# A change to a kernel

A Trainium2 kernel in raw Bass. Each change is traced through the code before it is run; then its result is given, and at the end why.

## The inputs

From the reference program:

~~~python
kernel_name = 'mk_flamingo_gated_d2_seqx_r4_b6da94'
~~~

The reference program's inputs, by name, type and shape:

~~~text
x: float32 [4, 512, 512]
ctx_2048: float32 [4, 512, 512]
mask_BxSxS2_ff0: float32 [4, 512, 512]
g_xattn: float32 [2]
g_ffn: float32 [2]
L0_ffn_w_r: float32 [512]
L0_ffn_b_r: float32 []
L0_ffn_w1: float32 [512, 2048]
L0_ffn_b1: float32 [2048]
L0_ffn_w2: float32 [2048, 512]
L0_ffn_b2: float32 [512]
L1_xattn_wq: float32 [512, 512]
L1_xattn_bq: float32 [512]
L1_xattn_wk: float32 [512, 512]
L1_xattn_bk: float32 [512]
L1_xattn_wv: float32 [512, 512]
L1_xattn_bv: float32 [512]
L1_xattn_wo: float32 [512, 512]
L1_xattn_bo: float32 [512]
L1_ffn_W1: float32 [2048, 512]
L1_ffn_W2: float32 [512, 2048]
~~~

## The kernel

This version passes the check below. Parts that the changes do not touch are left out, as marked.

~~~python
from contextlib import ExitStack
import concourse.bass as bass
from concourse import mybir
F32 = mybir.dt.float32
BF16 = mybir.dt.bfloat16
I32 = mybir.dt.int32
F32R = mybir.dt.float32r
FP8 = mybir.dt.float8e4
ALU = mybir.AluOpType
ACT = mybir.ActivationFunctionType
AX = mybir.AxisListType
P = 128
LN_EPS = 1e-5
W8_EPS = 1e-8
BIT_EPS = 1e-5
QMAX = 127.0
ROUND = 1.5 * 2.0 ** 23
# ... lines 18 to 20 left out
def rows(ap, b):
    return ap[b].rearrange("(t p) c -> p t c", p=P)
class Link:
    def __init__(self, eng, semaphore, per, b):
        self.eng, self.sem, self.per, self.b, self.count = eng, semaphore, per, b, 0
    def wait(self):
        self.eng.wait_ge(self.sem, self.b * self.per + self.count)
    def __call__(self, ins):
        ins.then_inc(self.sem, 1)
        self.count += 1
        self.wait()
# ... lines 32 to 35 left out
def layer_norm_root(dve, link, stats, mv, var, rstd, nr_a, nr_b):
    link.wait()
# ... lines 38 to 41 left out
    link.wait()
# ... lines 43 to 46 left out
    for _ in range(NEWTON_STEPS):
        link(dve.scalar_tensor_tensor(nr_a[:, :], rstd[:, :], -0.5, rstd[:, :], ALU.mult, ALU.mult))
        link(dve.tensor_tensor(nr_b[:, :], nr_a[:, :], var[:, :], ALU.mult))
        link(dve.scalar_tensor_tensor(rstd[:, :], nr_b[:, :], 1.5, rstd[:, :], ALU.add, ALU.mult))
class Shared:
    pass
def gated_decoder(
    nc: bass.Bass, x, ctx_in, mask, g_xattn, g_ffn, w_r, b_r, w1, b1, w2, b2,
    wq, bq, wk, bk, wv, bv, wo, bo, bw1, bw2, x_mid, out,
# ... lines 56 to 72 stand in the diff
    CT_ = C // P
    FT = DF // P
    PAIRS = FT // 2
    KEEP = S // 2
    JT = KEEP // P
    SIG_SCALE = float(S) ** -0.5
    assert B == CT_
    ident, ident_b, ones, gates, psum = sh.ident, sh.ident_b, sh.ones, sh.gates, sh.psum
    gate_x0, gate_f0 = gates[:, 0:1], gates[:, 2:3]
    with ExitStack() as ctx:
        def sb(name, shape, dt=F32):
            return ctx.enter_context(nc.sbuf_tensor(name, shape, dt))
        def region(name, nbytes):
            sb(name, [P, nbytes // 4])
            return nc.sbuf_base - nbytes
        def at(name, shape, dt, offset):
            return nc.alloc_sbuf_tensor_at(name, shape, dt, offset=offset)
# ... lines 90 to 95 stand in the diff
        sig_at = region("sig_at", 16 * K)
        rank_at = region("rank_at", 6 * K)
        slot = sb("slot", [P, KEEP])
        earlier = sb("earlier", [P, T, S], BF16)
        w_r_row = sb("w_r_row", [P, C])
        b_r_col = sb("b_r_col", [P, 1])
        b1_col = sb("b1_col", [P, FT])
        b2_row = sb("b2_row", [P, C])
        w1_hi = sb("w1_hi", [P, CT_, DF], F32R)
# ... lines 105 to 114 stand in the diff
        rstd = sb("rstd", [P, T])
        nr_a = sb("nr_a", [P, T])
        nr_b = sb("nr_b", [P, T])
        c_in = at("c_in", [P, T, C], F32, w2_at)
        c_hi = at("c_hi", [P, T, C], F32R, w2_at + 8 * K)
        c_lo = at("c_lo", [P, T, C], F32R, w2_at + 16 * K)
# ... lines 121 to 149 left out
        x_loaded = sem("x_loaded")
# ... lines 151 to 156 left out
        xn_lo_ready = sem("xn_lo_ready")
# ... lines 158 to 172 left out
        xsel_psum = sem("xsel_psum")
# ... lines 174 to 180 left out
        osel_ready = sem("osel_ready")
        osel_hi_ready = sem("osel_hi_ready")
        osel_lo_ready = sem("osel_lo_ready")
# ... lines 184 to 189 stand in the diff
        with nc.Block() as block:
            @block.gpsimd
            def _(pool):
                pool.dma_start(w1_raw[:, 0, :], w1[0:P, :]).then_inc(w1_loaded, 16)
                pool.memset(ident[:, :], 0.0).then_inc(pool_const, 1)
                pool.memset(ident_b[:, :], 0.0).then_inc(pool_const, 1)
                pool.memset(ones[:, :], 1.0).then_inc(pool_const, 1)
# ... lines 197 to 202 left out
                pool.affine_select(out=earlier[:, :, :], in_=earlier[:, :, :], compare_op=ALU.is_gt, fill=0.0, base=0,
                                   pattern=[[P, T], [-1, S]], channel_multiplier=1).then_inc(pool_const, 1)
                pool.tensor_copy(slot[:, :], slot_i[:, :]).then_inc(pool_const, 1)
                def batch(b, more):
# ... lines 207 to 211 left out
                    if more:
                        pool.dma_start(w1_raw[:, b + 1, :], w1[(b + 1) * P:(b + 2) * P, :]).then_inc(w1_loaded, 16)
# ... lines 214 to 218 left out
            def _(sp):
                sp.dma_start(xres[:, 0, :, :], rows(x, 0)).then_inc(x_loaded, 16)
                sp.dma_start(c_in[:, :, :], rows(ctx_in, 0)).then_inc(c_loaded, 16)
                def next_inputs(b):
                    sp.wait_ge(xn_ready, b * T + T)
                    sp.dma_start(xres[:, b + 1, :, :], rows(x, b + 1)).then_inc(x_loaded, 16)
                    sp.wait_ge(ctxT_psum, b * CT_ + CT_)
                    sp.wait_ge(c_lo_ready, b * T + T)
                    sp.dma_start(c_in[:, :, :], rows(ctx_in, b + 1)).then_inc(c_loaded, 16)
                with sp.Fori(0, B - 1) as b:
# ... lines 229 to 238 stand in the diff
                act.dma_start(gates[:, 2:4], g_ffn.partition_broadcast(P)).then_inc(gates_loaded, 16)
                act.dma_start(w_r_row[:, :], w_r.partition_broadcast(P)).then_inc(consts_loaded, 16)
                act.dma_start(b_r_col[:, :], b_r.partition_broadcast(P)).then_inc(consts_loaded, 16)
                act.dma_start(b2_row[:, :], b2.partition_broadcast(P)).then_inc(consts_loaded, 16)
                act.dma_start(b1_col[:, :], b1.rearrange("(f p) -> p f", p=P),
# ... lines 244 to 246 left out
                def context_highs(b):
                    act.wait_ge(c_loaded, b * 16 + 16)
                    for t in range(T):
                        act.copy(c_hi[:, t, :], c_in[:, t, :]).then_inc(c_hi_ready, 1)
                def normed_highs(n):
                    for t in range(T):
                        act.wait_ge(xn_ready, n * T + t + 1)
                        act.copy(xn_hi[:, t, :], xn[:, t, :]).then_inc(xn_hi_ready, 1)
                def sigmoid(b, n):
                    act.wait_ge(sig_psum, b * CT_ + n + 1)
                    act.activation(sig[:, n, :], psum[n][:, :], ACT.Sigmoid, scale=SIG_SCALE).then_inc(sig_ready, 1)
                    act.wait_ge(sig_ready, b * CT_ + n + 1)
                    act.copy(sig_hi[:, n, :], sig[:, n, :]).then_inc(sig_hi_ready, 1)
                def cross_attend(b, more):
                    sigmoid(b, 0)
                    for c in range(CT_):
                        act.wait_ge(ctxT_psum, b * CT_ + c + 1)
                        act.copy(ctxT_hi[:, c, :], psum[4 + c][:, :]).then_inc(ctxT_hi_ready, 1)
# ... lines 265 to 425 left out
            def _(dve):
# ... lines 427 to 475 left out
                def route(link, b):
                    token_stats(link, b)
                    normed(link, b)
                    for t in range(T):
                        dve.wait_ge(xn_ready, (b + B) * T + t + 1)
                        link(dve.tensor_tensor_reduce(rank_a[:, :], xn[:, t, :], w_r_row[:, :], 1.0, 0.0, ALU.mult, ALU.add,
                                                      score[:, t:t + 1]))
                    dve.tensor_scalar(score_b[:, :], score[:, :], b_r_col[:, 0:1], None, ALU.add).then_inc(score_ready, 1)
                    normed_lows(b + B)
                def assign_slots(link, b):
                    dve.wait_ge(score_row_ready, b + 1)
                    dve.wait_ge(score_ready, b + 1)
                    for t in range(T):
                        link(dve.scalar_tensor_tensor(rank_a[:, :], score_row[:, :], score_b[:, t:t + 1], earlier[:, t, :],
                                                      ALU.is_equal, ALU.mult))
                        link(dve.scalar_tensor_tensor(rank_b[:, :], score_row[:, :], score_b[:, t:t + 1], rank_a[:, :],
                                                      ALU.is_gt, ALU.add, accum_out=rank[:, t:t + 1]))
                        dve.tensor_scalar(onehot[:, t, :], slot[:, :], rank[:, t:t + 1], None,
                                          ALU.is_equal).then_inc(onehot_ready, 1)
                def gathered_highs(b):
# ... lines 496 to 501 stand in the diff
                        route(link, b + 1)
                        dve.wait_ge(onehotT_psum, b * JT + JT)
# ... lines 504 to 509 stand in the diff
                    for j in range(JT):
                        dve.wait_ge(osel_hi_ready, b * JT + j + 1)
                        dve.tensor_tensor(osel_lo[:, j, :], osel[:, j, :], osel_hi[:, j, :].bitcast(F32),
                                          ALU.subtract).then_inc(osel_lo_ready, 1)
                    for t in range(T):
                        dve.wait_ge(ffn_psum, b * T + t + 1)
                        dve.scalar_tensor_tensor(xres[:, b, t, :], psum[4 + t][:, :], gate_f0, xres[:, b, t, :],
                                                 ALU.mult, ALU.add).then_inc(x2_ready, 1)
# ... lines 518 to 521 left out
                residual(B - 1)
                assign_slots(link, 0)
                gathered_highs(0)
# ... lines 525 to 531 stand in the diff
    CT_ = C // P
    FT = DF // P
    FQ = DF // 512
    HEADS = 16
    HD = C // HEADS
# ... lines 537 to 539 left out
    Q_SCALE = float(HD) ** -0.5
    ident, ident_b, ones, psum, psum_b = sh.ident, sh.ident_b, sh.ones, sh.psum, sh.psum_b
    gate_x1, gate_f1 = sh.gates[:, 1:2], sh.gates[:, 3:4]
    with ExitStack() as ctx:
        def sb(name, shape, dt=F32):
            return ctx.enter_context(nc.sbuf_tensor(name, shape, dt))
        def region(name, nbytes):
            sb(name, [P, nbytes // 4])
            return nc.sbuf_base - nbytes
        def at(name, shape, dt, offset):
            return nc.alloc_sbuf_tensor_at(name, shape, dt, offset=offset)
# ... lines 551 to 559 stand in the diff
        bk_col = sb("bk_col", [P, CT_])
        wqT = sb("wqT", [P, CT_, C], BF16)
        woT = sb("woT", [P, CT_, C], BF16)
        wkT = sb("wkT", [P, CT_, C])
# ... lines 564 to 581 stand in the diff
        var = sb("var2", [P, T])
        rstd = sb("rstd2", [P, T])
        nr_a = sb("nr_a2", [P, T])
        nr_b = sb("nr_b2", [P, T])
        held = sb("held", [P, 16])
        amax = sb("amax", [P, T])
        scale = sb("scale", [P, T])
        inv = sb("inv", [P, T])
        gscale = sb("gscale", [P, T])
        h_unit = sb("h_unit", [P, T])
# ... lines 592 to 607 stand in the diff
        c_in = at("c_in2", [P, T, C], F32, arena + 16 * K)
        ctxT = at("ctxT2", [P, CT_, S], F32, arena + 24 * K)
        k_hi = at("k_hi", [P, CT_, S], F32R, arena)
        k_lo = at("k_lo", [P, CT_, S], F32R, arena + 8 * K)
        q_hi = at("q_hi", [P, CT_, S], F32R, arena)
        q_lo = at("q_lo", [P, CT_, S], F32R, arena + 8 * K)
# ... lines 614 to 633 stand in the diff
        chain2 = sem("chain2")
        ctxT_psum = sem("ctxT_psum2")
# ... lines 636 to 649 left out
        q_scaled = sem("q_scaled")
# ... lines 651 to 678 left out
        def unit(u):
            hg, i = divmod(u, UH)
            return hg, i // 2, 2 * (hg % 2) + i % 2
        LN_LINKS = 2 * T + 3 + 3 * NEWTON_STEPS
        Q_LINKS = LN_LINKS + T + 3 + T
        CHAIN2 = Q_LINKS + HG + 3 + T + 1 + 2 * T + LN_LINKS + T + 4 + T + 5 * T
# ... lines 685 to 701 stand in the diff
                    sp.wait_ge(k_hi_ready, b * CT_ + CT_)
                    sp.wait_ge(k_lo_ready, b * CT_ + CT_)
                    for g, part in enumerate((k_hi, k_lo, k_hi, k_lo)):
                        for r in range(HPG):
                            sp.dma_start(k4[HD * g:HD * (g + 1), r::HPG, :].bitcast(F32),
                                         part[HD * r:HD * (r + 1), :, :].bitcast(F32)).then_inc(k_stacked, 16)
                def stack_queries(b):
                    for half in range(2):
                        sp.wait_ge(q_hi_ready, b * CT_ + 2 * half + 2)
                        sp.wait_ge(q_lo_ready, b * CT_ + 2 * half + 2)
                        for g, part in enumerate((q_hi, q_hi, q_lo, q_lo)):
                            for r in range(HPG):
# ... lines 714 to 722 stand in the diff
                    sp.dma_start(x_in[:, :, :], rows(x_mid, b + 1)).then_inc(x_loaded, 16)
                    sp.wait_ge(av_psum, b * HG + HG - 1)
                    load_context(b + 1)
                    sp.wait_ge(masked_ready, b * UNITS + UNITS)
                    sp.dma_start(m_in[:, :, :], rows(mask, b + 1)).then_inc(m_loaded, 16)
                    stack_keys(b + 1)
                    stack_queries(b + 1)
                    sp.wait_ge(x_done, b * T + T + 1)
                    sp.dma_start(rows(out, b), xres[:, :, :]).then_inc(out_stored, 16)
                sp.wait_ge(x_done, B * T + 1)
                sp.dma_start(rows(out, B - 1), xres[:, :, :]).then_inc(out_stored, 16)
                sp.wait_ge(out_stored, 16 * B + 1)
            @block.scalar
            def _(act):
                act.dma_start(bv_row[:, :], bv.partition_broadcast(P)).then_inc(biases_loaded, 16)
                act.dma_start(bo_row[:, :], bo.partition_broadcast(P)).then_inc(biases_loaded, 16)
                act.dma_start(bq_col[:, :], bq.rearrange("(c p) -> p c", p=P),
# ... lines 740 to 764 stand in the diff
                        act.copy(ctxT[:, c, :], psum[c][:, :]).then_inc(ctxT_ready, 1)
                def key_highs(b, tiles):
                    for c in tiles:
                        act.wait_ge(k_psum, b * CT_ + c + 1)
                        act.activation(k_hi[:, c, :], psum[4 + c][:, :], ACT.Identity,
                                       bias=bk_col[:, c:c + 1]).then_inc(k_hi_ready, 1)
                def turned_rows(n):
                    for i in range(2):
                        act.wait_ge(qxT_psum, 2 * n + i + 1)
                        act.copy(qxT[:, 2 * i:2 * i + 2, :], psum_b[i][:, :]).then_inc(qxT_ready, 1)
                def query_scales(b):
                    act.wait_ge(sxrow_psum, b + 1)
                    act.copy(sx_row[:, :], psum[6][:, :]).then_inc(sxrow_ready, 1)
                def query_highs(b):
                    act.wait_ge(k_stacked, b * 16 * STACKS + 16 * STACKS)
                    for c in range(CT_):
                        act.wait_ge(q_scaled, b * CT_ + c + 1)
                        act.activation(q_hi[:, c, :], xn[:, c, :], ACT.Identity,
                                       bias=bq_col[:, c:c + 1]).then_inc(q_hi_ready, 1)
                def attend(b):
                    for s in range(STEPS):
                        if s < UNITS:
# ... lines 787 to 792 left out
                            act.activation(probs[:, u % 4, :], psum[u % 4][:, :], ACT.Exp, scale=-1.0,
                                           bias=neg_max[:, u:u + 1],
                                           accum_out=prob_sum[:, nt, h:h + 1]).then_inc(probs_ready, 1)
# ... lines 796 to 809 left out
                def hidden(b, t):
                    for f in range(FQ):
# ... lines 812 to 814 left out
                        act.activation(hact[:, t % 2, 512 * f:512 * f + 512], psum[2 + f][:, :], ACT.Silu,
                                       scale=h_unit[:, t:t + 1]).then_inc(h_ready, 1)
                def hidden_turned(b, t):
                    for i in range(2):
                        act.wait_ge(hqT_psum, (b * T + t) * 2 + i + 1)
                        act.copy(hqT[:, t % 2, 8 * i:8 * i + 8, :], psum_b[6 + i][:, :]).then_inc(hqT_ready, 1)
                def batch(b, more):
# ... lines 822 to 839 left out
                        turned_rows(3 * b + 3)
                        query_highs(b + 1)
# ... lines 842 to 892 stand in the diff
                            mm = pe.transpose(psum_b[c // 2][:, (c % 2) * C + t * P:(c % 2) * C + (t + 1) * P],
                                              qx[:, t, c * P:(c + 1) * P], ident_b[:, :])
# ... lines 895 to 1000 left out
                def batch(b, more):
# ... lines 1002 to 1028 left out
                    if more:
                        pe.wait_ge(hqT_ready, (b * T + 1) * 2 + 2)
                        pe.wait_ge(x_done, b * T + 2 + 1)
                        pe.wait_ge(h_ready, (b * T + T) * FQ)
                        queries(b + 1)
# ... lines 1034 to 1090 stand in the diff
                                          ALU.add).then_inc(link.sem, 1)
                        link.count += 1
                    link.wait()
                    for t in range(T):
                        dve.tensor_scalar(qx[:, t, :], xn[:, t, :], -ROUND, None, ALU.add).then_inc(qx_ready, 1)
                def normed(link, src):
                    layer_norm(dve, link, src)
                    for t in range(T):
                        dve.tensor_scalar(xn[:, t, :], src[:, t, :], mv[:, t, 0:1], rstd[:, t:t + 1],
                                          ALU.subtract, ALU.mult).then_inc(link.sem, 1)
                        link.count += 1
                    link.wait()
# ... lines 1103 to 1106 left out
                def key_lows(b, tiles):
                    for c in tiles:
                        dve.wait_ge(k_hi_ready, b * CT_ + c + 1)
                        dve.scalar_tensor_tensor(k_lo[:, c, :], psum[4 + c][:, :], bk_col[:, c:c + 1],
                                                 k_hi[:, c, :].bitcast(F32), ALU.add, ALU.subtract).then_inc(k_lo_ready, 1)
                def biased_values(b):
                    for t in range(T):
                        dve.wait_ge(v_psum, b * T + t + 1)
                        dve.tensor_tensor(vv[:, t, :], psum[4 + t][:, :], bv_row[:, :], ALU.add).then_inc(v_ready, 1)
                def query_rows(b, link):
                    dve.wait_ge(x_loaded, b * 16 + 16)
                    normed(link, x_in)
                    w8_scales(link)
                    dve.memset(held[:, 9:10], 0.0).then_inc(sx_ready, 1)
                    quantize(link)
                def query_parts(b):
                    dve.wait_ge(sxrow_ready, b + 1)
                    for c in range(CT_):
                        dve.wait_ge(q_psum, b * CT_ + c + 1)
                        dve.scalar_tensor_tensor(xn[:, c, :], psum[2 + c][:, :], swq_col[:, c:c + 1], sx_row[:, :],
                                                 ALU.mult, ALU.mult).then_inc(q_scaled, 1)
                    for c in range(CT_):
                        dve.wait_ge(q_hi_ready, b * CT_ + c + 1)
                        dve.scalar_tensor_tensor(q_lo[:, c, :], xn[:, c, :], bq_col[:, c:c + 1],
                                                 q_hi[:, c, :].bitcast(F32), ALU.add, ALU.subtract).then_inc(q_lo_ready, 1)
                def attend(b, link):
                    dve.wait_ge(m_loaded, b * 16 + 16)
                    for s in range(STEPS):
                        if s < UNITS:
# ... lines 1136 to 1141 left out
                            dve.tensor_tensor_reduce(psum[u % 4][:, :], psum[u % 4][:, :], m_in[:, nt, :], -1.0, LOWEST,
                                                     ALU.add, ALU.min, neg_max[:, u:u + 1]).then_inc(masked_ready, 1)
                        if 8 <= s < 8 + T:
                            t = s - 8
                            dve.wait_ge(out_stored, b * 16 + 1)
                            dve.scalar_tensor_tensor(xres[:, t, :], bo_row[:, :], gate_x1, x_in[:, t, :],
                                                     ALU.mult, ALU.add).then_inc(x_used, 1)
# ... lines 1149 to 1175 left out
                def hidden_rows(b, t, link):
                    dve.wait_ge(h_ready, (b * T + t + 1) * FQ)
                    link(dve.tensor_reduce(h_amax[:, t:t + 1], hact[:, t % 2, :], AX.X, ALU.max,
                                           apply_absolute_value=True))
# ... lines 1180 to 1193 left out
                def batch(b, more):
# ... lines 1195 to 1223 left out
                    if more:
                        query_rows(b + 1, link)
                    hidden_rows(b, 2, link)
                    residual(b, 1)
                    hidden_rows(b, 3, link)
                    if more:
                        query_parts(b + 1)
                    residual(b, 2)
                    residual(b, 3)
                    assert link.count == CHAIN2 + more * Q_LINKS, link.count
# ... lines 1234 to 1242 stand in the diff
_INS = ['x', 'ctx_2048', 'mask_BxSxS2_ff0', 'g_xattn', 'g_ffn', 'L0_ffn_w_r', 'L0_ffn_b_r', 'L0_ffn_w1', 'L0_ffn_b1',
        'L0_ffn_w2', 'L0_ffn_b2', 'L1_xattn_wq', 'L1_xattn_bq', 'L1_xattn_wk', 'L1_xattn_bk', 'L1_xattn_wv',
        'L1_xattn_bv', 'L1_xattn_wo', 'L1_xattn_bo', 'L1_ffn_W1', 'L1_ffn_W2']
def kernel(**inputs):
# ... lines 1247 to 1257 left out
    shape = tuple(inputs['x'].shape)
    x_mid = nc.dram_tensor("x_mid_dram", shape, _mybir.dt.float32, kind="Internal").ap()
# ... lines 1260 to 1263 left out
~~~

## The check

Each version is built for the chip and then run in the instruction-level simulator with its race detector on. The run must end, and the outputs must be finite and agree with the reference within bounds. A version can fail by a data race, a semaphore race, a deadlock, NaN or inf, wrong values, a read of memory that it has not written, or a refusal by the build. The simulator fills memory that was never written with NaN and refuses most reads of bytes that still belong to an earlier tile.

## Change 1, to the kernel above

~~~diff
--- before.py
+++ after.py
@@ -56,17 +56,22 @@
 ):
     with ExitStack() as ctx:
         sh = Shared()
+        C = x.shape[2]
         def sb(name, shape, dt=F32):
             return ctx.enter_context(nc.sbuf_tensor(name, shape, dt))
         sh.ident = sb("ident", [P, P])
         sh.ident_b = sb("ident_b", [P, P], BF16)
         sh.ones = sb("ones", [P, P])
         sh.gates = sb("gates", [P, 4])
+        sh.w_amax = sb("w_amax", [P, 2, C // P])
+        sh.w_scale = sb("w_scale", [P, 2, C // P])
+        sh.w_inv = sb("w_inv", [P, 2, C // P])
         sh.psum = [ctx.enter_context(nc.psum_tensor(f"psum{i}", [P, 512], F32)) for i in range(8)]
         sh.psum_b = [t[:, :].bitcast(BF16) for t in sh.psum]
-        layer0(nc, sh, x, ctx_in, g_xattn, g_ffn, w_r, b_r, w1, b1, w2, b2, x_mid)
-        layer1(nc, sh, x_mid, ctx_in, mask, wq, bq, wk, bk, wv, bv, wo, bo, bw1, bw2, out)
-def layer0(nc, sh, x, ctx_in, g_xattn, g_ffn, w_r, b_r, w1, b1, w2, b2, x_mid):
+        sh.front = nc.sbuf_base
+        layer0(nc, sh, x, ctx_in, g_xattn, g_ffn, w_r, b_r, w1, b1, w2, b2, wq, wk, wv, wo, x_mid)
+        layer1(nc, sh, x_mid, ctx_in, mask, bq, bk, bv, bo, bw1, bw2, out)
+def layer0(nc, sh, x, ctx_in, g_xattn, g_ffn, w_r, b_r, w1, b1, w2, b2, wq, wk, wv, wo, x_mid):
     B, S, C = x.shape
     DF = w1.shape[1]
     T = S // P
@@ -90,6 +95,12 @@
         def sem(name):
             return ctx.enter_context(nc.semaphore(name))
         K = 1024
+        xn = sb("xn", [P, T, C])
+        xres = sb("xres", [P, B, T, C])
+        xn_hi = sb("xn_hi", [P, T, C], F32R)
+        xn_lo = sb("xn_lo", [P, T, C], F32R)
+        w_in = [at(f"w_in{i}", [P, CT_, C], F32, sh.front + 8 * K * i) for i in range(4)]
+        w_whole = at("w_whole", [P, 2, CT_, C], BF16, sh.front + 40 * K)
         w1_lo_at = region("w1_lo_at", 32 * K)
         w2_at = region("w2_at", 32 * K)
         ctxT_at = region("ctxT_at", 16 * K)
@@ -105,10 +116,6 @@
         w1_raw = at("w1_raw", [P, CT_, DF], F32, w1_lo_at)
         w1_lo = at("w1_lo", [P, CT_, DF], F32R, w1_lo_at)
         w2_sb = at("w2_sb", [P, FT, C], F32, w2_at)
-        xres = sb("xres", [P, B, T, C])
-        xn = sb("xn", [P, T, C])
-        xn_hi = sb("xn_hi", [P, T, C], F32R)
-        xn_lo = sb("xn_lo", [P, T, C], F32R)
         stats = sb("stats", [P, T, 6])
         mv = sb("mv", [P, T, 2])
         var = sb("var", [P, T])
@@ -184,6 +191,8 @@
         ffn_psum = sem("ffn_psum")
         x2_ready = sem("x2_ready")
         x2_stored = sem("x2_stored")
+        w_loaded = [sem(f"w_loaded_{n}") for n in ("wv", "wq", "wo", "wk")]
+        chain_w = sem("chain_w")
         LN_LINKS = 2 * T + 3 + 3 * NEWTON_STEPS
         CHAIN_A = LN_LINKS
         CHAIN_B = LN_LINKS + 3 * T
@@ -229,10 +238,19 @@
                     next_inputs(b)
                 sp.wait_ge(sig_psum, B * CT_)
                 sp.dma_start(w2_sb[:, :, :], w2.rearrange("(f p) c -> p f c", p=P)).then_inc(w2_loaded, 16)
-                with sp.Fori(0, B) as b:
+                for b in range(B):
                     sp.wait_ge(x2_ready, b * T + T)
                     sp.dma_start(rows(x_mid, b), xres[:, b, :, :]).then_inc(x2_stored, 16)
+                    if b < 3:
+                        sp.wait_ge(x2_stored, 16 * (b + 1))
+                        w = (wq, wo, wk)[b]
+                        sp.dma_start(w_in[b + 1][:, :, :], w.rearrange("(t p) c -> p t c", p=P)).then_inc(w_loaded[b + 1], 16)
+                    if b == B - 2:
+                        sp.wait_ge(xn_lo_ready, 2 * B * T)
+                        sp.dma_start(w_in[0][:, :, :], wv.rearrange("(t p) c -> p t c", p=P)).then_inc(w_loaded[0], 16)
                 sp.wait_ge(x2_stored, 16 * B)
+                for loaded in w_loaded:
+                    sp.wait_ge(loaded, 16)
             @block.scalar
             def _(act):
                 act.dma_start(gates[:, 0:2], g_xattn.partition_broadcast(P)).then_inc(gates_loaded, 16)
@@ -496,6 +514,22 @@
                     for i in range(2):
                         dve.wait_ge(xsel_psum, b * 4 + 2 * i + 1)
                         dve.tensor_copy(xselT_hi[:, 2 * i:2 * i + 2, :], psum[4 + 2 * i][:, :]).then_inc(xsel_hi_ready, 1)
+                def whole_weights():
+                    link = Link(dve, chain_w, 0, 0)
+                    dve.wait_ge(xsel_psum, 4 * B)
+                    for i in range(2):
+                        w = w_in[1 + i]
+                        dve.wait_ge(w_loaded[1 + i], 16)
+                        link(dve.tensor_reduce(sh.w_amax[:, i, :], w[:, :, :], AX.X, ALU.max, apply_absolute_value=True))
+                        link(dve.tensor_scalar(sh.w_scale[:, i, :], sh.w_amax[:, i, :], 1.0 / QMAX, W8_EPS,
+                                               ALU.mult, ALU.max))
+                        link(dve.reciprocal(sh.w_inv[:, i, :], sh.w_scale[:, i, :]))
+                        for t in range(CT_):
+                            dve.tensor_scalar(w[:, t, :], w[:, t, :], sh.w_inv[:, i, t:t + 1], ROUND,
+                                              ALU.mult, ALU.add).then_inc(link.sem, 1)
+                            link.count += 1
+                        link.wait()
+                        link(dve.tensor_scalar(w_whole[:, i, :, :], w[:, :, :], -ROUND, None, ALU.add))
                 def feed_forward(b, more):
                     link = Link(dve, chain_b, CHAIN_B, b + 1)
                     if more:
@@ -504,6 +538,8 @@
                         assign_slots(link, b + 1)
                         assert link.count == CHAIN_B
                         gathered_highs(b + 1)
+                    else:
+                        whole_weights()
                     for j in range(JT):
                         dve.wait_ge(osel_psum, b * JT + j + 1)
                         dve.tensor_tensor(osel[:, j, :], psum[j][:, :], b2_row[:, :], ALU.add).then_inc(osel_ready, 1)
@@ -525,7 +561,7 @@
                 with dve.Fori(0, B - 1) as b:
                     feed_forward(b, True)
                 feed_forward(B - 1, False)
-def layer1(nc, sh, x_mid, ctx_in, mask, wq, bq, wk, bk, wv, bv, wo, bo, bw1, bw2, out):
+def layer1(nc, sh, x_mid, ctx_in, mask, bq, bk, bv, bo, bw1, bw2, out):
     B, S, C = x_mid.shape
     DF = bw1.shape[0]
     T = S // P
@@ -551,9 +587,15 @@
         def sem(name):
             return ctx.enter_context(nc.semaphore(name))
         K = 1024
+        q4_at = region("q4_at", 32 * K)
+        assert q4_at == sh.front
+        m_at = region("m_at", 8 * K)
+        qx = sb("qx", [P, T, C], BF16)
+        attnT = sb("attnT", [P, 2, 256])
+        sx_row = sb("sx_row", [P, S])
         arena = region("arena", 32 * K)
         k4_at = region("k4_at", 32 * K)
-        q4_at = region("q4_at", 32 * K)
+        xres_at = region("xres_at", 8 * K)
         bv_row = sb("bv_row", [P, C])
         bo_row = sb("bo_row", [P, C])
         bq_col = sb("bq_col", [P, CT_])
@@ -564,18 +606,16 @@
         wvT = sb("wvT", [P, CT_, C])
         bw1T = sb("bw1T", [P, CT_, DF], FP8)
         bw2T = sb("bw2T", [P, FT, C], FP8)
-        w_amax = sb("w_amax", [P, 2, CT_])
-        w_scale = sb("w_scale", [P, 2, CT_])
-        w_inv = sb("w_inv", [P, 2, CT_])
         swq_col = sb("swq_col", [P, CT_])
         swo_row = sb("swo_row", [P, C])
-        bw_part = sb("bw_part", [P, 2, FT])
+        bw_part = sb("bw_part", [P, 2, 4])
         bw_sum = sb("bw_sum", [P, 2])
         bw_mean = sb("bw_mean", [P, 2])
         bw_inv = sb("bw_inv", [P, 2])
+        round_col = sb("round_col", [P, 1])
         x_in = sb("x_in2", [P, T, C])
-        m_in = sb("m_in", [P, T, S])
-        xres = sb("xres2", [P, T, C])
+        m_in = at("m_in", [P, T, S], F32, m_at)
+        xres = at("xres2", [P, T, C], F32, xres_at)
         xn = sb("xn2", [P, T, C])
         stats = sb("stats2", [P, T, 6])
         mv = sb("mv2", [P, T, 2])
@@ -592,16 +632,13 @@
         h_amax = sb("h_amax", [P, T])
         h_inv = sb("h_inv", [P, T])
         h_scale = sb("h_scale", [P, T])
-        qx = sb("qx", [P, T, C], BF16)
         qxT = sb("qxT", [P, CT_, S], BF16)
-        sx_row = sb("sx_row", [P, S])
         vv = sb("vv", [P, T, C])
         neg_max = sb("neg_max", [P, UNITS])
         prob_sum = sb("prob_sum", [P, T, HEADS])
         prob_inv = sb("prob_inv", [P, T, HEADS])
         probs_at = region("probs_at", 8 * K)
         probs = at("probs", [P, 4, S], F32, probs_at)
-        attnT = sb("attnT", [P, 2, 256])
         k4 = at("k4", [P, HEADS, S], F32R, k4_at)
         q4 = at("q4", [P, HEADS, S], F32R, q4_at)
         probsT = at("probsT", [P, 2, HPG, T, 256], F32, arena)
@@ -614,20 +651,26 @@
         hact = at("hact", [P, 2, DF], F32, arena)
         hq = at("hq", [P, 2, DF], BF16, arena + 16 * K)
         hqT = at("hqT", [P, 2, FT, P], BF16, arena + 24 * K)
-        w_q = [qx, at("w_q1", [P, CT_, C], BF16, probs_at)]
-        w_in = [at(f"w_in{i}", [P, CT_, C], F32, q4_at + 8 * K * i) for i in range(4)]
-        bw_in = [at("bw_in0", [P, FT * C], F32, k4_at), at("bw_in1", [P, FT * C], F32, arena)]
-        bw_q = [at(f"bw_q{i}", [P, FT * C], BF16, q4_at + 16 * K * i) for i in range(2)]
-        setup_loaded = [sem(f"setup_loaded_{n}") for n in ("wk", "wv", "wq", "wo", "bw1", "bw2")]
+        wv_in, wq_in, wo_in, wk_in = [at(f"w_in2{i}", [P, CT_, C], F32, q4_at + 8 * K * i) for i in range(4)]
+        w_whole = at("w_whole2", [P, 2, CT_, C], BF16, q4_at + 40 * K)
+        BWC = FT * C // 4
+        bw_in = [at("bw_in0", [P, 4, BWC], F32, k4_at), at("bw_in1", [P, 4, BWC], F32, q4_at)]
+        bw_whole = [at(f"bw_whole{k}", [P, BWC], BF16, (xres_at, probs_at)[k // 2] + 4 * K * (k % 2)) for k in range(4)]
+        magnitudes = [at(f"magnitudes{k}", [P, BWC], BF16, m_at + 4 * K * k) for k in range(2)]
         biases_loaded = sem("biases_loaded")
+        bq_ready = sem("bq_ready")
         chain1 = sem("chain1")
-        wT_psum = sem("wT_psum")
-        wT_ready = sem("wT_ready")
-        wq_ready = sem("wq_ready")
-        bsum_ready = sem("bsum_ready")
-        bsum_psum = sem("bsum_psum")
-        srow_psum = sem("srow_psum")
-        setup_done = sem("setup_done")
+        linear_psum = sem("linear_psum")
+        linear_act_ready = sem("linear_act_ready")
+        linear_dve_ready = sem("linear_dve_ready")
+        bw_loaded = [[sem(f"bw{i + 1}_loaded_{k}") for k in range(4)] for i in range(2)]
+        magnitude_ready = sem("magnitude_ready")
+        bw_sum_psum = sem("bw_sum_psum")
+        bw_inv_ready = sem("bw_inv_ready")
+        bw_rounding = sem("bw_rounding")
+        bw_whole_ready = sem("bw_whole_ready")
+        bwT_psum = sem("bwT_psum")
+        bwT_ready = [sem("bwT_ready_even"), sem("bwT_ready_odd")]
         x_loaded = sem("x_loaded2")
         c_loaded = sem("c_loaded2")
         m_loaded = sem("m_loaded")
@@ -685,17 +728,16 @@
         def layer_norm(dve, link, src):
             layer_norm_stats(dve, link, src, stats)
             layer_norm_root(dve, link, stats, mv, var, rstd, nr_a, nr_b)
+        def bwT_bank(i, n):
+            return psum_b[n % 3][:, :].rearrange("p (a b) -> p a b", a=(2, 8)[i])
+        def bwT_half(i, n):
+            k, half = divmod(n, 2)
+            if i == 0:
+                return bw1T[:, 2 * half:2 * half + 2, 512 * k:512 * (k + 1)]
+            return bw2T[:, 8 * half:8 * half + 8, P * k:P * (k + 1)]
         with nc.Block() as block:
             @block.sync
             def _(sp):
-                for i, w in ((2, wq), (3, wo), (0, wk), (1, wv)):
-                    sp.dma_start(w_in[i][:, :, :], w.rearrange("(t p) c -> p t c", p=P)).then_inc(setup_loaded[i], 16)
-                sp.dma_start(bw_in[0][:, :].rearrange("p (t c) -> p t c", t=FT),
-                             bw1.rearrange("(t p) c -> p t c", p=P)).then_inc(setup_loaded[4], 16)
-                sp.dma_start(bw_in[1][:, :].rearrange("p (t f) -> p t f", t=CT_),
-                             bw2.rearrange("(t p) f -> p t f", p=P)).then_inc(setup_loaded[5], 16)
-                sp.dma_start(x_in[:, :, :], rows(x_mid, 0)).then_inc(x_loaded, 16)
-                sp.dma_start(m_in[:, :, :], rows(mask, 0)).then_inc(m_loaded, 16)
                 def load_context(b):
                     sp.dma_start(c_in[:, :, :], rows(ctx_in, b)).then_inc(c_loaded, 16)
                 def stack_keys(b):
@@ -714,9 +756,19 @@
                                 heads = slice(2 * half * HPG + r, 2 * (half + 1) * HPG, HPG)
                                 sp.dma_start(q4[HD * g:HD * (g + 1), heads, :].bitcast(F32),
                                              part[HD * r:HD * (r + 1), 2 * half:2 * half + 2, :].bitcast(F32)).then_inc(q_stacked[half], 16)
-                sp.wait_ge(setup_done, 1)
                 load_context(0)
+                sp.dma_start(x_in[:, :, :], rows(x_mid, 0)).then_inc(x_loaded, 16)
+                for k in range(4):
+                    sp.dma_start(bw_in[0][:, k, :].rearrange("p (t c) -> p t c", t=FT // 4),
+                                 bw1[BWC // C * P * k:BWC // C * P * (k + 1), :].rearrange("(t p) c -> p t c", p=P)).then_inc(bw_loaded[0][k], 16)
+                sp.wait_ge(linear_psum, 4 * CT_)
+                for k in range(4):
+                    sp.dma_start(bw_in[1][:, k, :], bw2[P * k:P * (k + 1), :]).then_inc(bw_loaded[1][k], 16)
+                sp.wait_ge(magnitude_ready, 8)
+                sp.dma_start(m_in[:, :, :], rows(mask, 0)).then_inc(m_loaded, 16)
+                sp.wait_ge(bw_whole_ready, 4)
                 stack_keys(0)
+                sp.wait_ge(bw_whole_ready, 8)
                 stack_queries(0)
                 with sp.Fori(0, B - 1) as b:
                     sp.wait_ge(x_used, b * T + T)
@@ -740,25 +792,29 @@
                               allow_slow_non_contiguous=True).then_inc(biases_loaded, 16)
                 act.dma_start(bk_col[:, :], bk.rearrange("(c p) -> p c", p=P),
                               allow_slow_non_contiguous=True).then_inc(biases_loaded, 16)
-                for i, dst in enumerate((wqT, woT)):
-                    for c in range(CT_):
-                        act.wait_ge(wT_psum, i * CT_ + c + 1)
-                        act.copy(dst[:, c, :], psum_b[c][:, 0:C]).then_inc(wT_ready, 1)
-                act.wait_ge(srow_psum, 1)
-                act.copy(swo_row[:, :], psum[4][:, :]).then_inc(wT_ready, 1)
-                for i, dst in enumerate((wkT, wvT)):
-                    for c in range(CT_):
-                        act.wait_ge(wT_psum, (2 + i) * CT_ + c + 1)
-                        act.copy(dst[:, c, :], psum[c][:, :]).then_inc(wT_ready, 1)
-                for i in range(8):
-                    act.wait_ge(wT_psum, 4 * CT_ + i + 1)
-                    act.copy(bw1T[:, i // 2, 1024 * (i % 2):1024 * (i % 2) + 1024], psum_b[i][:, :], saturate=False).then_inc(wT_ready, 1)
-                for i in range(8):
-                    act.wait_ge(wT_psum, 4 * CT_ + 8 + i + 1)
-                    act.copy(bw2T[:, 2 * i:2 * i + 2, :], psum_b[i][:, :], saturate=False).then_inc(wT_ready, 1)
-                act.wait_ge(biases_loaded, 64)
-                act.mul(bq_col[:, :], bq_col[:, :], Q_SCALE).then_inc(wT_ready, 1)
-                act.wait_ge(wT_ready, 4 * CT_ + 18)
+                for c in range(CT_):
+                    act.wait_ge(linear_psum, c + 1)
+                    act.copy(wqT[:, c, :], psum_b[c][:, 0:C]).then_inc(linear_act_ready, 1)
+                for c in range(CT_):
+                    act.wait_ge(linear_psum, 2 * CT_ + c + 1)
+                    act.copy(wkT[:, c, :], psum[c][:, :]).then_inc(linear_act_ready, 1)
+                act.wait_ge(linear_psum, 4 * CT_ + 1)
+                act.copy(swo_row[:, :], psum[0][:, :]).then_inc(linear_act_ready, 1)
+                def magnitude(i, k):
+                    n = 4 * i + k
+                    act.wait_ge(bw_loaded[i][k], 16)
+                    if n >= 2:
+                        act.wait_ge(magnitude_ready, n - 1)
+                    act.activation(magnitudes[n % 2][:, :], bw_in[i][:, k, :], ACT.Abs,
+                                   accum_out=bw_part[:, i, k:k + 1]).then_inc(magnitude_ready, 1)
+                def round_chunk(i, k):
+                    act.wait_ge(bw_inv_ready, i + 1)
+                    act.activation(bw_in[i][:, k, :], bw_in[i][:, k, :], ACT.Identity, scale=bw_inv[:, i:i + 1],
+                                   bias=round_col[:, 0:1]).then_inc(bw_rounding, 1)
+                def turned_bw(i):
+                    for n in range(1, 8, 2):
+                        act.wait_ge(bwT_psum, 8 * i + n + 1)
+                        act.activation(bwT_half(i, n), bwT_bank(i, n), ACT.Sign, saturate=False).then_inc(bwT_ready[1], 1)
                 def turned_context(b):
                     for c in range(CT_):
                         act.wait_ge(ctxT_psum, b * CT_ + c + 1)
@@ -842,51 +898,63 @@
                     hidden_turned(b, 2)
                     hidden_turned(b, 3)
                 turned_context(0)
-                key_highs(0, range(CT_))
+                act.wait_ge(biases_loaded, 64)
+                act.mul(bq_col[:, :], bq_col[:, :], Q_SCALE).then_inc(bq_ready, 1)
+                for c in range(CT_):
+                    magnitude(0, c)
+                    key_highs(0, (c,))
+                for k in range(4):
+                    round_chunk(0, k)
+                magnitude(1, 0)
+                magnitude(1, 1)
+                turned_bw(0)
+                magnitude(1, 2)
+                magnitude(1, 3)
                 query_scales(0)
                 turned_rows(0)
+                act.wait_ge(bq_ready, 1)
+                for k in range(4):
+                    round_chunk(1, k)
                 query_highs(0)
+                turned_bw(1)
                 with act.Fori(0, B - 1) as b:
                     batch(b, True)
                 batch(B - 1, False)
             @block.tensor
             def _(pe):
                 for i in range(2):
-                    pe.wait_ge(wq_ready, i + 1)
                     for c in range(CT_):
-                        if i:
-                            pe.wait_ge(wT_ready, c + 1)
                         for t in range(CT_):
-                            mm = pe.transpose(psum_b[c][:, t * P:(t + 1) * P], w_q[i][:, t, c * P:(c + 1) * P], ident_b[:, :])
-                        mm.then_inc(wT_psum, 1)
+                            mm = pe.transpose(psum_b[4 * i + c][:, t * P:(t + 1) * P], w_whole[:, i, t, c * P:(c + 1) * P],
+                                              ident_b[:, :])
+                        mm.then_inc(linear_psum, 1)
+                for i, (w, ready) in enumerate(((wk_in, linear_act_ready), (wv_in, linear_dve_ready))):
+                    for c in range(CT_):
+                        pe.wait_ge(ready, c + 1)
+                        for t in range(CT_):
+                            mm = pe.transpose(psum[4 * i + c][:, t * P:(t + 1) * P], w[:, t, c * P:(c + 1) * P], ident[:, :])
+                        mm.then_inc(linear_psum, 1)
+                pe.wait_ge(linear_act_ready, CT_ + 1)
                 for t in range(CT_):
-                    mm = pe.transpose(psum[4][:, t * P:(t + 1) * P], w_scale[:, 1, t:t + 1].to_broadcast([P, P]), ident[:, :])
-                mm.then_inc(srow_psum, 1)
-                for i in range(2):
-                    pe.wait_ge(setup_loaded[i], 16)
-                    for c in range(CT_):
-                        pe.wait_ge(wT_ready, (1 + i) * CT_ + i + c + 1)
-                        for t in range(CT_):
-                            mm = pe.transpose(psum[c][:, t * P:(t + 1) * P], w_in[i][:, t, c * P:(c + 1) * P], ident[:, :])
-                        mm.then_inc(wT_psum, 1)
-                pe.wait_ge(wT_ready, 4 * CT_ + 1)
-                for i in range(2):
-                    pe.wait_ge(bsum_ready, 2 * i + 1)
-                    if i:
-                        pe.wait_ge(wT_ready, 4 * CT_ + 9)
-                    pe.matmul(psum[7][:, 0:2], ones[:, :], bw_sum[:, 0:2], start=True, stop=True).then_inc(bsum_psum, 1)
-                    pe.wait_ge(bsum_ready, 2 * i + 2)
-                    for k in range(8):
-                        if i:
-                            pe.wait_ge(wT_ready, 4 * CT_ + 1 + k + 1)
+                    mm = pe.transpose(psum[0][:, t * P:(t + 1) * P], sh.w_scale[:, 1, t:t + 1].to_broadcast([P, P]), ident[:, :])
+                mm.then_inc(linear_psum, 1)
+                def bw_sums(i):
+                    pe.wait_ge(magnitude_ready, 4 * i + 4)
+                    pe.matmul(psum[3][:, 0:4], ones[:, :], bw_part[:, i, :], start=True, stop=True).then_inc(bw_sum_psum, 1)
+                def turn_bw(i):
+                    for n in range(8):
+                        k, half = divmod(n, 2)
+                        if half == 0:
+                            pe.wait_ge(bw_whole_ready, 4 * i + k + 1)
+                        if n >= 3:
+                            pe.wait_ge(bwT_ready[(n - 3) % 2], 4 * i + (n - 3) // 2 + 1)
                         for j in range(8):
                             if i == 0:
-                                f = 8 * (k % 2) + j
-                                o = f * C + (k // 2) * P
+                                o = (j % 4) * C + (2 * half + j // 4) * P
                             else:
-                                o = (j % 4) * DF + (2 * k + j // 4) * P
-                            mm = pe.transpose(psum_b[k][:, j * P:(j + 1) * P], bw_q[i][:, o:o + P], ident_b[:, :])
-                        mm.then_inc(wT_psum, 1)
+                                o = (8 * half + j) * P
+                            mm = pe.transpose(psum_b[n % 3][:, j * P:(j + 1) * P], bw_whole[k][:, o:o + P], ident_b[:, :])
+                        mm.then_inc(bwT_psum, 1)
                 def turn_rows():
                     for c in range(CT_):
                         for t in range(T):
@@ -1034,57 +1102,63 @@
                         pe.wait_ge(sxrow_ready, b + 2)
                     down(b, 2)
                     down(b, 3)
-                pe.wait_ge(wT_ready, 4 * CT_ + 18)
+                pe.wait_ge(linear_act_ready, 2 * CT_ + 1)
                 context(0)
+                pe.wait_ge(linear_dve_ready, 2 * CT_)
                 keys(0, range(CT_))
+                bw_sums(0)
                 values(0)
+                turn_bw(0)
+                for k in range(2):
+                    pe.wait_ge(bwT_ready[k], 4)
+                pe.wait_ge(bw_inv_ready, 1)
                 pe.wait_ge(v_ready, T)
                 queries(0)
                 pe.wait_ge(sxrow_ready, 1)
+                pe.wait_ge(q_scaled, 2)
+                bw_sums(1)
+                pe.wait_ge(q_scaled, CT_)
+                turn_bw(1)
+                for k in range(2):
+                    pe.wait_ge(bwT_ready[k], 8)
+                pe.wait_ge(bw_inv_ready, 2)
                 with pe.Fori(0, B - 1) as b:
                     batch(b, True)
                 batch(B - 1, False)
             @block.vector
             def _(dve):
-                link = Link(dve, chain1, 0, 0)
-                for i in range(2):
-                    dve.wait_ge(setup_loaded[2 + i], 16)
-                    w = w_in[2 + i]
-                    link(dve.tensor_reduce(w_amax[:, i, :], w[:, :, :], AX.X, ALU.max, apply_absolute_value=True))
-                    link(dve.tensor_scalar(w_scale[:, i, :], w_amax[:, i, :], 1.0 / QMAX, W8_EPS, ALU.mult, ALU.max))
-                    link(dve.reciprocal(w_inv[:, i, :], w_scale[:, i, :]))
-                    for t in range(CT_):
-                        link(dve.tensor_scalar(w[:, t, :], w[:, t, :], w_inv[:, i, t:t + 1], ROUND, ALU.mult, ALU.add))
-                    dve.tensor_scalar(w_q[i][:, :, :], w[:, :, :], -ROUND, None, ALU.add).then_inc(wq_ready, 1)
-                link(dve.tensor_scalar(swq_col[:, :], w_scale[:, 0, :], Q_SCALE, None, ALU.mult))
-                link(dve.memset(bw_sum[:, :], 0.0))
-                for i in range(2):
-                    bw = bw_in[i]
-                    dve.wait_ge(setup_loaded[4 + i], 16)
-                    link(dve.tensor_reduce(bw_part[:, i, :], bw[:, :].rearrange("p (t c) -> p t c", t=FT), AX.X, ALU.add,
-                                           apply_absolute_value=True))
-                    dve.tensor_reduce(bw_sum[:, i:i + 1], bw_part[:, i, :], AX.X, ALU.add).then_inc(bsum_ready, 1)
-                    dve.wait_ge(bsum_psum, i + 1)
-                    link(dve.tensor_scalar(bw_mean[:, i:i + 1], psum[7][:, i:i + 1], 1.0 / (DF * C), BIT_EPS,
-                                           ALU.mult, ALU.max))
-                    link(dve.reciprocal(bw_inv[:, i:i + 1], bw_mean[:, i:i + 1]))
-                    dve.wait_ge(wT_psum, (4 - 2 * i) * CT_)
-                    if i:
-                        dve.wait_ge(wq_ready, 2)
-                    for k in range(4):
-                        part = bw[:, 2048 * k:2048 * (k + 1)]
-                        link(dve.tensor_scalar(part, part, bw_inv[:, i:i + 1], ROUND, ALU.mult, ALU.add))
-                        link(dve.tensor_scalar(part, part, -ROUND, 1.0, ALU.add, ALU.min))
-                        ins = dve.tensor_scalar(bw_q[i][:, 2048 * k:2048 * (k + 1)], part, -1.0, None, ALU.max)
-                        if k < 3:
-                            link(ins)
-                    ins.then_inc(bsum_ready, 1)
-                    dve.wait_ge(bsum_ready, 2 * i + 2)
-                dve.wait_ge(wT_psum, 4 * CT_ + 16)
-                dve.memset(held[:, 10:11], 0.0).then_inc(setup_done, 1)
-                dve.wait_ge(biases_loaded, 64)
+                for c in range(CT_):
+                    dve.wait_ge(linear_psum, CT_ + c + 1)
+                    dve.tensor_copy(woT[:, c, :], psum_b[4 + c][:, 0:C]).then_inc(linear_dve_ready, 1)
+                dve.memset(round_col[:, :], ROUND).then_inc(chain1, 1)
+                dve.tensor_scalar(swq_col[:, :], sh.w_scale[:, 0, :], Q_SCALE, None, ALU.mult).then_inc(chain1, 1)
+                for c in range(CT_):
+                    dve.wait_ge(linear_psum, 3 * CT_ + c + 1)
+                    dve.tensor_copy(wvT[:, c, :], psum[4 + c][:, :]).then_inc(linear_dve_ready, 1)
                 dve.memset(held[:, 7:8], 0.0).then_inc(x_done, 1)
                 dve.memset(held[:, 8:9], 0.0).then_inc(out_stored, 1)
+                setup_link = Link(dve, chain1, 0, 0)
+                setup_link.count = 2
+                setup_link.wait()
+                def bw_unit(i):
+                    link = setup_link
+                    dve.wait_ge(bw_sum_psum, i + 1)
+                    link(dve.tensor_reduce(bw_sum[:, i:i + 1], psum[3][:, 0:4], AX.X, ALU.add))
+                    link(dve.tensor_scalar(bw_mean[:, i:i + 1], bw_sum[:, i:i + 1], 1.0 / (DF * C), BIT_EPS,
+                                           ALU.mult, ALU.max))
+                    dve.reciprocal(bw_inv[:, i:i + 1], bw_mean[:, i:i + 1]).then_inc(bw_inv_ready, 1)
+                def whole_chunks(i):
+                    for k in range(4):
+                        dve.wait_ge(bw_rounding, 4 * i + k + 1)
+                        if i:
+                            dve.wait_ge(bwT_psum, 2 * k + 2)
+                        dve.tensor_scalar(bw_whole[k][:, :], bw_in[i][:, k, :], -ROUND, None,
+                                          ALU.add).then_inc(bw_whole_ready, 1)
+                def turned_bw(i):
+                    for n in range(0, 8, 2):
+                        dve.wait_ge(bwT_psum, 8 * i + n + 1)
+                        dve.tensor_scalar(bwT_half(i, n), bwT_bank(i, n), 1.0, -1.0, ALU.min, ALU.max,
+                                          saturate=False).then_inc(bwT_ready[0], 1)
                 def quantize(link):
                     for t in range(T):
                         dve.tensor_scalar(xn[:, t, :], xn[:, t, :], inv[:, t:t + 1], ROUND, ALU.mult,
@@ -1234,9 +1308,16 @@
                 link = Link(dve, chain2, CHAIN2, 0)
                 query_rows(0, link)
                 assert link.count == Q_LINKS
+                dve.wait_ge(biases_loaded, 64)
                 key_lows(0, range(CT_))
+                bw_unit(0)
+                whole_chunks(0)
                 biased_values(0)
+                turned_bw(0)
                 query_parts(0)
+                bw_unit(1)
+                whole_chunks(1)
+                turned_bw(1)
                 with dve.Fori(0, B - 1) as b:
                     batch(b, True)
                 batch(B - 1, False)
~~~

### Trace

1. Hunks in order.
 - Shared setup: `w_amax`, `w_scale`, `w_inv` move to `sh`, and `sh.front` records the SBUF base.
 - layer0 layout: `xn`, `xres`, `xn_hi`, `xn_lo` move to the front, with `w_in[0..3]` and `w_whole` laid over them.
 - layer0 semaphores: `w_loaded` (4) and `chain_w`.
 - layer0 SP: a static loop stores x_mid and loads wq, wo, wk, wv.
 - layer0 DVE: `whole_weights()` runs in the last `feed_forward`.
 - layer1 layout: `q4_at` comes first, then `m_at`, `qx`, `attnT`, `sx_row`, `arena`, `k4_at`, `xres_at`. New are `round_col`, `w_whole2`, `bw_whole`, `magnitudes`, and 4-chunk `bw_in`.
 - layer1 semaphores: `bq_ready`, `linear_*`, `bw_loaded`, `magnitude_ready`, `bw_sum_psum`, `bw_inv_ready`, `bw_rounding`, `bw_whole_ready`, `bwT_psum`, `bwT_ready`.
 - layer1 SP, ACT, PE, DVE: setup is rewritten and interleaved with batch 0's keys, values and queries.

2. layer0 overlay. With T = 4, C = 512, B = 4, offsets from `sh.front` are: `xn` 0-8K, `xres` 8-40K, `xn_hi` 40-48K, `xn_lo` 48-56K. `w_in[0]` lies on `xn`, `w_in[b+1]` lies on `xres[:, b]`, and `w_whole` (2·4·512·2 = 8K) lies on `xn_hi`. Can a load overwrite a row still being stored? For b = 0 SP waits `x2_stored` 16, with one store in flight, and then loads wq. At b = 2 the count is 48 before wk. `xres[:, 3]` (32-40K) is untouched. Closed by `sp.wait_ge(x2_stored, 16 * (b + 1))`.

3. Is `xn` free for wv? At b = 2 SP waits `xn_lo_ready` 32. The last increments come from `normed_lows(3 + B)` in `route`, after the score links. DVE has waited for those reductions, and the lows use `xn_hi`, which ACT makes from `xn`. Ordered as far as printed.

4. `whole_weights` writes `w_whole` after `xsel_psum` ≥ 16, four per batch by the indices of `gathered_highs`. Its chain runs 3 links, 4 counted increments, a wait and one link per weight: 8, then 16. `w_in[1]` is wq under `w_loaded[1]`, and `w_in[2]` is wo under `w_loaded[2]`. The indices match.

5. layer1 layout from `q4_at`: q4 0-32K, m 32-40K, `qx` 40-44K, `attnT` 44-46K, `sx_row` 46-48K, `arena` 48-80K, `k4` 80-112K, `xres` 112-120K. `w_whole2` at 40K covers exactly `qx`, `attnT`, `sx_row`. Can DVE's `quantize` overwrite `qx` before PE reads `w_whole`? DVE first waits `linear_psum` up to 3·4+3+1 = 16, and counts 1..8 are the `w_whole` transposes. No overwrite. `bw_in[1]` on q4 is loaded after `linear_psum` 16, when wk and wv have been read.

6. PE linear setup. The wq transposes use banks 0-3 and wo banks 4-7. wk waits `linear_act_ready` c+1 and wv waits `linear_dve_ready` c+1. The scale row goes to bank 0 after `linear_act_ready` 5, which is the first wk copy. `context(0)` waits for 9 = 4+4+1. All counts are met.

7. bw1 round. ACT's `magnitude(0, c)` alternates with `key_highs(0, (c,))`. PE's `bw_sums(0)` waits `magnitude_ready` 4 and writes bank 3, after the keys have consumed the context. DVE's `bw_unit(0)` waits `bw_sum_psum` 1. `setup_link` goes from 2 to 4, and the reciprocal brings `bw_inv_ready` to 1. ACT's `round_chunk(0, k)` waits for 1, and `bw_rounding` reaches 4. DVE's `whole_chunks(0)` brings `bw_whole_ready` to 4, then `biased_values(0)` and `turned_bw(0)` run. PE turn n = 3 needs `bwT_ready[0]` ≥ 1, n = 4 needs `bwT_ready[1]` ≥ 1, and n = 7 needs `bwT_ready[0]` ≥ 3 (n = 4 evacuated). ACT reaches `turned_bw(0)` after `magnitude(1, 0)` and `(1, 1)`, whose loads wait only on `linear_psum` 16. This round completes.

8. bw2 round, where the two engines' orders must be laid side by side.
 - ACT after `turned_bw(0)`: `magnitude(1, 2)`, `magnitude(1, 3)`, `query_scales(0)`, `turned_rows(0)`, `act.wait_ge(bq_ready, 1)`, `round_chunk(1, 0..3)`, `query_highs(0)`, `turned_bw(1)`.
 - DVE after `turned_bw(0)`: `query_parts(0)`, `bw_unit(1)`, `whole_chunks(1)`, `turned_bw(1)`.
 Question: who raises `bw_inv_ready` to 2? `round_chunk(1, 0)` begins with `act.wait_ge(bw_inv_ready, i + 1)`, which is 2. The only increment is the `dve.reciprocal(...)` in `bw_unit`, once per call. The second therefore comes from `bw_unit(1)`, which DVE issues after all of `query_parts(0)`.

9. What does `query_parts(0)` wait for? Its first loop needs `sxrow_ready` 1 and `q_psum` 1..4. ACT has passed `query_scales` and `turned_rows`, so PE's `queries(0)` can supply these and `q_scaled` reaches 4. The second loop, for c = 0, executes `dve.wait_ge(q_hi_ready, b * CT_ + c + 1)`, which is 1. `q_hi_ready` is incremented only in `query_highs`, and ACT places `query_highs(0)` after the four `round_chunk(1, k)`. Hence:
 - ACT stands at `bw_inv_ready` ≥ 2 with value 1 and needs DVE's `bw_unit(1)`.
 - DVE stands at `q_hi_ready` ≥ 1 with value 0 and needs ACT's `query_highs(0)`.
 Each engine has its own in-order instruction stream, as the Trainium skill's Architecture page describes (one sequencer and program counter per engine, meeting only through semaphores). A wait at the head therefore is not bypassed.

10. Could anything else release the cycle? PE runs `bw_sums(1)` after `q_scaled` 2 and `magnitude_ready` 8, so `bw_sum_psum` = 2 is available, but DVE is not at `bw_unit(1)`. PE then waits in `turn_bw(1)` for `bw_whole_ready` 5. SP has finished `stack_keys(0)` and holds at `bw_whole_ready` 8. Neither increments `q_hi_ready` or `bw_inv_ready`. No printed line breaks the cycle.

11. Remaining places. Bank 3 for `bw_sums(1)` held query c = 1 and is guarded by `q_scaled` 2. `bw_whole[k]` reuse is guarded by `bwT_psum` 2k+2. `m_in` over `magnitudes` is guarded by `magnitude_ready` 8. ACT writes `probs` only after `turned_bw(1)` has waited for `bwT_psum` 16. The `saturate` keyword on `tensor_scalar` and `activation` cannot be judged from the printed lines, and it rests on the builder.

12. Weighing. Data placement and PSUM reuse hold where printed. The circular wait between ACT and DVE in layer1's setup lies on every schedule and comes before any output is stored. The forecast is that the run stops there: ACT on `bw_inv_ready` ≥ 2, DVE on `q_hi_ready` ≥ 1.

Verdict before the run: it deadlocks (chance of passing: 3 in 100).

### Result

The version deadlocked.

~~~text
DeadlockException: Deadlock detected!
simulate(): machine quiescent with 51 timeline(s) still parked — deadlock:
  core 0 I-1989: parked on SemWait { wait: SyncWait { sync_type: semaphore, id: 167, ant_name: Some("bw_whole_ready"), wait_mode: sem_ge_imm, wait_value: Some(8), wait_reg: None }, receive_overhead_ns: 0 }
  core 0 I-2214: parked on SemWait { wait: SyncWait { sync_type: semaphore, id: 165, ant_name: Some("bw_inv_ready"), wait_mode: sem_ge_imm, wait_value: Some(2), wait_reg: None }, receive_overhead_ns: 8 }
  core 0 I-3524: parked on SemWait { wait: SyncWait { sync_type: semaphore, id: 167, ant_name: Some("bw_whole_ready"), wait_mode: sem_ge_imm, wait_value: Some(5), wait_reg: None }, receive_overhead_ns: 29 }
[cut]
~~~

## Trying a fix

Steps 8 to 10 found it. The printed waits match them: ACT at `bw_inv_ready` 2, PE at `bw_whole_ready` 5, SP at 8; the list is cut before DVE's. The repair must let `query_highs(0)` run before `round_chunk(1, 0)`, so that `query_parts(0)` can finish.

~~~diff
--- before.py
+++ after.py
@@ -914,7 +914,7 @@
                 turned_rows(0)
                 act.wait_ge(bq_ready, 1)
+                query_highs(0)
                 for k in range(4):
                     round_chunk(1, k)
-                query_highs(0)
                 turned_bw(1)
                 with act.Fori(0, B - 1) as b:
~~~

`query_highs(0)` needs `k_stacked`, which SP supplies after `bw_whole_ready` 4, and `q_scaled`, which comes before DVE's blocked wait. DVE then reaches `bw_unit(1)`. `q_hi` lies in `arena` and `bw_in[1]` on `q4_at`, so the swap adds no overlap, and every count stays. The remaining risk is a race or a wrong value in the rewritten setup or the left-out batch code that the deadlock hid. Chance of passing: 85 in 100.

The patched version passed the check.

The run confirms that the reordered setup ends with values within bounds and no race reported; the patched version was not run on a chip. It cures the cycle and keeps the whole change. The swap adds no constraint that DVE's order did not already impose: `bw_unit(1)` comes after all of `query_parts(0)`, so the rounding of bw2 could not begin before `query_highs(0)` had run. Moving `query_highs(0)` is not the only repair, although the text before the patch says that it must run first. From the code, DVE could instead call `bw_unit(1)` in the setup between the two loops of `query_parts(0)`, after the `q_scaled` increments and before the first wait on `q_hi_ready`; ACT's order could then stay.

## Why change 1 failed

The rule that decides the case is that waits on two in-order streams must not each stand ahead of the other's producer. It follows from the skill's Architecture page: each engine has its own instruction stream, and they meet only through semaphores. A chip would hang too; the skill's hang guide lists unsatisfiable waits as a cause (not run).

Before the change, DVE did both weight roundings itself and raised `setup_done` before `query_parts(0)`, so no rounding depended on ACT's place in the query work.

The trace in hindsight. The forecast was right, by the true cause. Steps 8 and 9 decided it by setting the two engine orders side by side, and step 10 placed PE and SP at the waits that the message prints. Step 11 left open whether the builder takes `saturate` on these instructions; the build produced a program that ran to the deadlock, and the patched version keeps the keyword, so that doubt is settled. Steps 3 and 4 leaned on left-out lines for `normed_lows` and the gather; the patched version keeps those layouts and passes.

To carry over. When setup work is interleaved with a helper shared with the loop, write each engine's wait and increment order side by side. Check that no wait, wherever it stands in a helper, has a producer that sits on another engine behind a wait that only a later instruction of this engine can satisfy, directly or through further engines.
